# Retiming of the attention phase's DMA schedule: stores of normalised output and transposes of the high query halves move later in the per-group transfer list

A Trainium2 kernel in raw Bass, reviewed for correctness before it was run.

## The reference

~~~python
import numpy as np
import jax
import jax.numpy as jnp
def _softmax(x, axis=-1):
    return jax.nn.softmax(x, axis=axis)
def _gelu(x):
    return jax.nn.gelu(x, approximate=True)
def _silu(x):
    return jax.nn.silu(x)
def _sigmoid(x):
    return jax.nn.sigmoid(x)
def _layernorm(x, axis=-1, eps=1e-05):
    m = jnp.mean(x, axis=axis, keepdims=True)
    v = jnp.var(x, axis=axis, keepdims=True)
    return (x - m) / jnp.sqrt(v + eps)
def _scatter_add(tgt, idx, src, axis=0):
    return tgt.at[idx].add(src)
def _segment_sum(src, seg, n):
    return jax.ops.segment_sum(src, seg, n)
kernel_name = 'mk_seq_preln_d1_jaxref_r4_17151c'
def setup_inputs(seed: int=0):
    np.random.seed(seed)
    _w = jnp.asarray
    def _L0_attn_setup():
        import jax, jax.numpy as jnp
        import numpy as np
        DIM_MODEL = 512
        DQK = 64
        DV = 64
        NUM_HEADS = 32
        NUM_GROUPS = 8
        H_PER_G = NUM_HEADS // NUM_GROUPS
        ROPE_THETA = 10000.0
        RMS_EPS = 1e-06
        def _rope(x):
            d = x.shape[-1]
            s = x.shape[-2]
            inv_freq = 1.0 / ROPE_THETA ** (jnp.arange(0, d, 2, dtype=jnp.float32) / d)
            ang = jnp.arange(s, dtype=jnp.float32)[:, None] * inv_freq[None, :]
            cos, sin = (jnp.cos(ang), jnp.sin(ang))
            x1, x2 = (x[..., :d // 2], x[..., d // 2:])
            return jnp.concatenate([x1 * cos - x2 * sin, x2 * cos + x1 * sin], axis=-1)
        key = jax.random.key(seed)
        k1, k2, k3 = jax.random.split(key, 3)
        b, s = (2, 512)
        concat = NUM_HEADS * DQK + NUM_GROUPS * (DQK + DV)
        x = jax.random.normal(k1, (b, s, DIM_MODEL), dtype=jnp.float32)
        w_in = jax.random.normal(k2, (concat, DIM_MODEL), dtype=jnp.float32) * DIM_MODEL ** (-0.5)
        w_out = jax.random.normal(k3, (DIM_MODEL, NUM_HEADS * DV), dtype=jnp.float32) * (NUM_HEADS * DV) ** (-0.5)
        rms_w = jnp.ones((DIM_MODEL,), dtype=jnp.float32)
        return {'x': x, 'w_in': w_in, 'w_out': w_out, 'rms_w': rms_w}
    _L0_attn_in = _L0_attn_setup()
    def _L0_ffn_setup():
        import jax, jax.numpy as jnp
        import numpy as np
        D_MODEL = 512
        D_EXPERT = 2048
        EPS = 1e-08
        def ternary_quant(w):
            scale = jnp.mean(jnp.abs(w)) + EPS
            q = jnp.clip(jnp.round(w / scale), -1.0, 1.0) * scale
            return w + jax.lax.stop_gradient(q - w)
        key = jax.random.key(seed)
        k_x, k_up, k_gate, k_down = jax.random.split(key, 4)
        std_in = 1.0 / np.sqrt(D_MODEL)
        std_exp = 1.0 / np.sqrt(D_EXPERT)
        return {'x': jax.random.normal(k_x, (4, 512, D_MODEL), dtype=jnp.float32), 'W_up': jax.random.normal(k_up, (D_EXPERT, D_MODEL), dtype=jnp.float32) * std_in, 'W_gate': jax.random.normal(k_gate, (D_EXPERT, D_MODEL), dtype=jnp.float32) * std_in, 'W_down': jax.random.normal(k_down, (D_MODEL, D_EXPERT), dtype=jnp.float32) * std_exp}
    _L0_ffn_in = _L0_ffn_setup()
    _d = {'L0_attn_x': _L0_attn_in['x'], 'L0_attn_w_in': _L0_attn_in['w_in'], 'L0_attn_w_out': _L0_attn_in['w_out'], 'L0_attn_rms_w': _L0_attn_in['rms_w'], 'L0_ffn_W_up': _L0_ffn_in['W_up'], 'L0_ffn_W_gate': _L0_ffn_in['W_gate'], 'L0_ffn_W_down': _L0_ffn_in['W_down']}
    _x0 = _d['L0_attn_x']
    _d['L0_attn_x'] = jax.random.normal(jax.random.fold_in(jax.random.key(seed), 1), (1, 2048, 512), dtype=_x0.dtype)
    del _x0
    return _d
def reference(L0_attn_x, L0_attn_w_in, L0_attn_w_out, L0_attn_rms_w, L0_ffn_W_up, L0_ffn_W_gate, L0_ffn_W_down):
    def _L0_attn_ref(x, w_in, w_out, rms_w):
        import jax, jax.numpy as jnp
        import numpy as np
        DIM_MODEL = 512
        DQK = 64
        DV = 64
        NUM_HEADS = 32
        NUM_GROUPS = 8
        H_PER_G = NUM_HEADS // NUM_GROUPS
        ROPE_THETA = 10000.0
        RMS_EPS = 1e-06
        def _rope(x):
            d = x.shape[-1]
            s = x.shape[-2]
            inv_freq = 1.0 / ROPE_THETA ** (jnp.arange(0, d, 2, dtype=jnp.float32) / d)
            ang = jnp.arange(s, dtype=jnp.float32)[:, None] * inv_freq[None, :]
            cos, sin = (jnp.cos(ang), jnp.sin(ang))
            x1, x2 = (x[..., :d // 2], x[..., d // 2:])
            return jnp.concatenate([x1 * cos - x2 * sin, x2 * cos + x1 * sin], axis=-1)
        b, s, _ = x.shape
        y = x * jax.lax.rsqrt(jnp.mean(x * x, axis=-1, keepdims=True) + RMS_EPS) * rms_w
        y = jnp.einsum('bsm,cm->bsc', y, w_in)
        cq = NUM_HEADS * DQK
        ck = NUM_GROUPS * DQK
        q, k, v = (y[..., :cq], y[..., cq:cq + ck], y[..., cq + ck:])
        q = q.reshape(b, s, NUM_GROUPS, H_PER_G, DQK).transpose(0, 2, 3, 1, 4)
        k = k.reshape(b, s, NUM_GROUPS, DQK).transpose(0, 2, 1, 3)[:, :, None]
        v = v.reshape(b, s, NUM_GROUPS, DV).transpose(0, 2, 1, 3)[:, :, None]
        q = _rope(q)
        k = _rope(k)
        qk = jnp.einsum('bghsd,bgxpd->bghsp', q, k) * DQK ** (-0.5)
        causal = jnp.tril(jnp.ones((s, s), dtype=bool))
        qk = jnp.where(causal, qk, -jnp.inf)
        attn = jax.nn.softmax(qk, axis=-1)
        o = jnp.einsum('bghsp,bgxpd->bghsd', attn, v)
        o = o.transpose(0, 3, 1, 2, 4).reshape(b, s, NUM_HEADS * DV)
        y = jnp.einsum('bsc,mc->bsm', o, w_out)
        return x + y
    def _L0_ffn_ref(x, W_up, W_gate, W_down):
        import jax, jax.numpy as jnp
        import numpy as np
        D_MODEL = 512
        D_EXPERT = 2048
        EPS = 1e-08
        def ternary_quant(w):
            scale = jnp.mean(jnp.abs(w)) + EPS
            q = jnp.clip(jnp.round(w / scale), -1.0, 1.0) * scale
            return w + jax.lax.stop_gradient(q - w)
        wu = ternary_quant(W_up)
        wg = ternary_quant(W_gate)
        wd = ternary_quant(W_down)
        up = jnp.einsum('bsd,ed->bse', x, wu)
        gate = jnp.einsum('bsd,ed->bse', x, wg)
        hidden = jax.nn.silu(up) * gate
        return jnp.einsum('bse,de->bsd', hidden, wd)
    x = L0_attn_x
    x = x + _L0_attn_ref(_layernorm(x, axis=-1), L0_attn_w_in, L0_attn_w_out, L0_attn_rms_w)
    x = x + _L0_ffn_ref(_layernorm(x, axis=-1), L0_ffn_W_up, L0_ffn_W_gate, L0_ffn_W_down)
    return x
_drawn_inputs = setup_inputs
def setup_inputs(seed=0):
    import zlib
    import numpy as np
    out = dict(_drawn_inputs(seed))
    spreads = {'L0_attn_rms_w': (1.0, 0.6)}
    factors = {}
    for name, (base, spread) in spreads.items():
        noise = np.random.default_rng([zlib.crc32(name.encode()), seed]).standard_normal(out[name].shape)
        drawn = base * np.exp(spread * noise) if base else spread * noise
        out[name] = jnp.asarray(drawn.astype(out[name].dtype))
    for name, factor in factors.items():
        out[name] = (out[name] * factor).astype(out[name].dtype)
    return out
~~~

## The kernel before

This version passed the check below.

Parts that the change does not touch are left out, as marked.

~~~python
import math
from contextlib import ExitStack
import numpy as np
import concourse.bass as bass
from concourse import mybir
F32 = mybir.dt.float32
F16 = mybir.dt.float16
BF16 = mybir.dt.bfloat16
ALU = mybir.AluOpType
ACT = mybir.ActivationFunctionType
AX = mybir.AxisListType
P = 128
S = 2048
D = 512
KT = D // P
TT = S // P
DH = 64
GROUPS = 8
HG = 4
ROPED = (HG + 1) * DH
GC = ROPED + DH
C = HG * GROUPS * DH
CT = C // P
CHUNK = 512
TPC = CHUNK // P
NCH = S // CHUNK
E = 2048
ET = E // P
NW = D * E // P
NQ = 4
QC = C // NQ
QN = NW // NQ
LN_EPS = 1e-5
RMS_EPS = 1e-6
Q_EPS = 1e-8
W_SCALE = 256.0
QK_SCALE = 0.25
SCALE = DH ** -0.5 / QK_SCALE ** 2
VW = DH + 1 + DH + 1
VU = 2 * DH + 1
def normalise(nc, x, rms_w, resid_dram, yh, yl, ident, ahead):
    x_v = x[0].rearrange("(n p) d -> p n d", p=P)
    r_v = resid_dram.rearrange("(n p) d -> p n d", p=P)
    with ExitStack() as ctx:
        sb = lambda name, shape, dt: ctx.enter_context(nc.sbuf_tensor(name, shape, dt))
        sem = lambda name: ctx.enter_context(nc.semaphore(name))
# ... lines 47 to 59 left out
        pt = ctx.enter_context(nc.psum_tensor("n_pt", [P, TPC, KT, P], F32))
# ... lines 61 to 65 left out
        half_set = sem("n_half_set")
        stat = sem("n_stat")
        aggr = sem("n_aggr")
        var_ready = sem("n_var_ready")
        rstd_ready = sem("n_rstd_ready")
        ln_ready = sem("n_ln_ready")
        z_ready = sem("n_z_ready")
        ssq_ready = sem("n_ssq_ready")
        ms_ready = sem("n_ms_ready")
        rrms_ready = sem("n_rrms_ready")
        y_ready = sem("n_y_ready")
        yt_ready = sem("n_yt_ready")
        hi_ready = sem("n_hi_ready")
        lo_ready = sem("n_lo_ready")
        z_out = sem("n_z_out")
        block = ctx.enter_context(nc.Block())
        tiles = lambda b: slice(b * TPC, (b + 1) * TPC)
        @block.sync
        def _(sp):
            for c in range(NCH):
                if c:
                    sp.dma_start(xin[:, tiles(c), :], x_v[:, tiles(c), :]).then_inc(x_in[c], 16)
                else:
                    for t in range(TPC):
                        sp.dma_start(xin[:, t, :], x_v[:, t, :]).then_inc(x_first[t], 16)
                    sp.dma_start(ident[:, :], ahead[0][1]).then_inc(ident_in, 16)
                    sp.dma_start(rmsw[:, :], rms_w.rearrange("(a d) -> a d", a=1).to_broadcast([P, D]))\
                        .then_inc(rmsw_in, 16)
            for to, source in ahead[1:]:
                sp.dma_start(to, source).then_inc(ahead_in, 16)
            for b in range(NCH):
                sp.wait_ge(z_ready, TPC * (b + 1))
                sp.dma_start(r_v[:, tiles(b), :], xin[:, tiles(b), :]).then_inc(z_out, 16)
            sp.wait_ge(z_out, 16 * NCH)
            sp.wait_ge(ahead_in, 16 * (len(ahead) - 1))
        @block.vector
        def _(dve):
            nc.vector.memset(mhalf[:, :], -0.5).then_inc(half_set, 1)
            def statistics(b):
                if b:
                    dve.wait_ge(x_in[b], 16)
                for t in range(TPC):
                    if b == 0:
                        dve.wait_ge(x_first[t], 16)
                    nc.vector.bn_stats(stats[:, b % 2, t, :], xin[:, b * TPC + t, :]).then_inc(stat, 1)
                dve.wait_ge(stat, TPC * (b + 1))
                for t in range(TPC):
                    nc.vector.bn_aggr(mv[:, b % 2, t, :], stats[:, b % 2, t, :]).then_inc(aggr, 1)
                dve.wait_ge(aggr, TPC * (b + 1))
                nc.vector.tensor_scalar(veps[:, b % 2, :].unsqueeze(2), mv[:, b % 2, :, 1:2], LN_EPS, None,
                                        ALU.add).then_inc(var_ready, 1)
            def layer_norm(b):
                dve.wait_ge(rstd_ready, b + 1)
                if b >= 2:
                    dve.wait_ge(z_ready, TPC * (b - 1))
                    dve.wait_ge(ssq_ready, TPC * (b - 1))
                for t in range(TPC):
                    nc.vector.tensor_scalar(ln[:, b % 2, t, :], xin[:, b * TPC + t, :], mv[:, b % 2, t, 0:1],
                                            rstd[:, b % 2, t:t + 1], ALU.subtract, ALU.mult).then_inc(ln_ready, 1)
            statistics(0)
            layer_norm(0)
            dve.wait_ge(rmsw_in, 16)
            for b in range(NCH):
                if b < NCH - 1:
                    statistics(b + 1)
                dve.wait_ge(ln_ready, TPC * (b + 1))
                dve.wait_ge(rrms_ready, b + 1)
                for t in range(TPC):
                    if b:
                        dve.wait_ge(yt_ready, TPC * (b - 1) + t + 1)
                    nc.vector.scalar_tensor_tensor(y[:, t, :], ln[:, b % 2, t, :], rrms[:, b % 2, t:t + 1], rmsw[:, :],
                                                   ALU.mult, ALU.mult).then_inc(y_ready, 1)
                if b < NCH - 1:
                    layer_norm(b + 1)
                for t in range(TPC):
                    cols = slice((b * TPC + t) * P, (b * TPC + t + 1) * P)
                    dve.wait_ge(hi_ready, b * TPC + t + 1)
                    nc.vector.tensor_tensor(yl[:, :, cols], pt[:, t], yh[:, :, cols], ALU.subtract).then_inc(lo_ready, 1)
        @block.gpsimd
        def _(pool):
            def inverse_std(b):
                pool.wait_ge(var_ready, b + 1)
                nc.gpsimd.tensor_tensor(rstd[:, b % 2, :], veps[:, b % 2, :], mhalf[:, :], ALU.pow).then_inc(rstd_ready, 1)
            pool.wait_ge(half_set, 1)
            inverse_std(0)
            for b in range(NCH):
                pool.wait_ge(ssq_ready, TPC * (b + 1))
                nc.gpsimd.tensor_scalar(meps[:, b % 2, :], ssq[:, b % 2, :], 1.0 / D, RMS_EPS, ALU.mult,
                                        ALU.add).then_inc(ms_ready, 1)
                pool.wait_ge(ms_ready, b + 1)
                nc.gpsimd.tensor_tensor(rrms[:, b % 2, :], meps[:, b % 2, :], mhalf[:, :], ALU.pow).then_inc(rrms_ready, 1)
                if b < NCH - 1:
                    inverse_std(b + 1)
                pool.wait_ge(ln_ready, TPC * (b + 1))
                for t in range(TPC):
                    n = b * TPC + t
                    nc.gpsimd.tensor_tensor(xin[:, n, :], xin[:, n, :], ln[:, b % 2, t, :], ALU.add).then_inc(z_ready, 1)
        @block.scalar
        def _(act):
            def squares(b):
                for t in range(TPC):
                    n = b * TPC + t
                    act.wait_ge(ln_ready, n + 1)
                    if n >= 2:
                        act.wait_ge(ssq_ready, n - 1)
                    nc.scalar.activation(sq[:, n % 2, :], ln[:, b % 2, t, :], ACT.Square,
                                         accum_out=ssq[:, b % 2, t:t + 1]).then_inc(ssq_ready, 1)
            squares(0)
            for b in range(NCH):
                for t in range(TPC):
                    n = b * TPC + t
                    act.wait_ge(yt_ready, n + 1)
                    nc.scalar.activation(yh[:, :, n * P:(n + 1) * P], pt[:, t], ACT.Copy).then_inc(hi_ready, 1)
                if b < NCH - 1:
                    squares(b + 1)
        @block.tensor
        def _(pe):
            pe.wait_ge(ident_in, 16)
            for n in range(TT):
                pe.wait_ge(y_ready, n + 1)
                if n >= TPC:
                    pe.wait_ge(lo_ready, n - TPC + 1)
                for k in range(KT):
                    last = nc.tensor.transpose(pt[:, n % TPC, k, :], y[:, n % TPC, k * P:(k + 1) * P], ident[:, :])
                last.then_inc(yt_ready, 1)
UNITS = NCH * HG
KEY_TILES = [TPC * (u // HG + 1) for u in range(UNITS)]
FIRST_STEP = [sum(KEY_TILES[:u]) for u in range(UNITS + 1)]
STEPS = FIRST_STEP[UNITS]
PIECES = STEPS
PV_LAG = 7
RING = 10
SBANKS = 3
OUT_LAG = PV_LAG - 2
V_LAG = 1
LOW_LAG = 3
HI_LAG = 5
QK_LOW_LAG = 6
TILES_KEPT = 4
HEAD = 3
POOL_STEPS = [i for i in range(STEPS) if i % 2]
DVE_STEPS = [i for i in range(STEPS) if i not in POOL_STEPS]
DVE_HEAD, POOL_HEAD = (sum(i < HEAD for i in steps) for steps in (DVE_STEPS, POOL_STEPS))
def step_of(i):
    u = max(w for w in range(UNITS) if FIRST_STEP[w] <= i)
    return u, i - FIRST_STEP[u]
def first_query_tile(c, j):
    return max(0, j - TPC * c)
def score_bank(i):
    return i % SBANKS if i < STEPS - 1 else 1
def bank_before(i):
    return next(p for p in range(i - 1, i - 1 - 2 * SBANKS, -1) if score_bank(p % STEPS) == score_bank(i))
EXP_AHEAD = -min(bank_before(i) for i in range(SBANKS + 1))
def opening():
    idle = [(None, None, [])] * QK_LOW_LAG
    out = [(None, ("proj", 0, t), []) for t in range(TPC)] + idle
    out += [(None, ("proj", 0, TPC + i), [(0, 0, i)]) for i in range(KEY_TILES[0])]
    out += [(None, None, [(0, 1, i)]) for i in range(KEY_TILES[1])]
    return out
def slots():
    jobs = {}
    def place(slots, ahead, c):
        for t in range(TPC):
            jobs[slots[t * len(slots) // TPC]] = ("proj", ahead, TPC * c + t)
    first = FIRST_STEP
    place(range(first[2], first[5] - 2), 0, 2)
    place(range(first[6] + 4, first[9] - 1), 0, 3)
    place(range(first[10] + 2, first[13]), 1, 0)
    place(range(first[14], first[15] + 4), 1, 1)
    out = []
    for u in range(UNITS):
        n = KEY_TILES[u]
        ahead, w = divmod(u + 2, UNITS)
        m = KEY_TILES[w]
        for j in range(n):
            pieces = [(ahead, w, i) for i in range(m) if i * n // m == j]
            out.append((FIRST_STEP[u] + j, jobs.get(FIRST_STEP[u] + j), pieces))
    return out
OPENING = opening()
SLOTS = slots()
JOBS = [job for _, job, _ in SLOTS if job]
def side_work(part):
    return [item for _, job, pieces in part
            for item in [("piece", *p) for p in pieces[:1]] + ([job] if job else []) + [("piece", *p) for p in pieces[1:]]]
OPENING_SIDE = side_work(OPENING)
SLOTS_SIDE = side_work(SLOTS)
def side_of(part):
    return OPENING_SIDE if part is OPENING else SLOTS_SIDE
OPENING_JOBS = [job for _, job, _ in OPENING if job]
W_SPLIT = {FIRST_STEP[9] + 3 * kt: kt for kt in range(KT)}
def transfers():
    last_proj = {}
    for n, (_, job, _) in enumerate(SLOTS):
        if job:
            last_proj[job[1], job[2] // TPC] = n
    timed = [(FIRST_STEP[2] + 2, ("store", 3, -1))]
    timed += [(FIRST_STEP[HG * (c + 1)] + OUT_LAG + 4, ("store", c, 0)) for c in range(NCH - 1)]
    for (ahead, c), n in last_proj.items():
        for h in range(HG):
            before = UNITS * ahead + HG * (c - 2) + h
            free = FIRST_STEP[before + 1] + 1
            timed.append((max(n + QK_LOW_LAG + 1, free), ("hh", c, h, ahead)))
        timed.append((n + QK_LOW_LAG + 1.5, ("k", c, 0, ahead)))
    for u in range(UNITS):
        ahead = int(u == 0)
        timed.append((FIRST_STEP[(u - 1) % UNITS] + 1.5, ("lm", *divmod(u, HG), ahead)))
    wrapped = [(n - STEPS, (*item[:3], item[3] - 1)) if n >= STEPS else (n, item) for n, item in timed]
    return [item for _, item in sorted(wrapped, key=lambda e: e[0])]
TRANSFERS = transfers()
def slot(part, n):
    return part[n] if 0 <= n < len(part) else (None, None, [])
def attention(nc, w_in_t, w_out_t, attn_dram, yh, yl, ident, consts, cos, sin, wraw, raw):
    w_v = w_in_t.rearrange("g (k p) n -> p g k n", p=P)
    out_v = attn_dram.rearrange("(c t p) (g d) -> p c t g d", p=P, c=NCH, g=GROUPS)
    with ExitStack() as ctx:
        sb = lambda name, shape, dt: ctx.enter_context(nc.sbuf_tensor(name, shape, dt))
        sem = lambda name: ctx.enter_context(nc.semaphore(name))
        ident16, big, mask_kq, mask_qk = (consts[:, i, :] for i in range(4))
        wh = sb("wh", [P, KT, GC], F16)
        wl = sb("wl", [P, KT, GC], F16)
        proj = sb("proj", [P, TILES_KEPT, ROPED], F32)
        rope_a = sb("rope_a", [P, TILES_KEPT, HG + 1, DH], F32)
        rope_b = sb("rope_b", [P, TILES_KEPT, HG + 1, DH], F32)
        qk_hi = sb("qk_hi", [P, 2, HG + 1, TPC, 2, DH], F16)
        qk_lo = sb("qk_lo", [P, 2, HG + 1, TPC, 2, DH], F16)
        k_hl = sb("k_hl", [P, 2, S], F16)
        k_h1 = sb("k_h1", [P, 2, S], F16)
        v = sb("v", [P, 2, TT, VW], F16)
        q_hh = sb("q_hh", [P, 2, HG, CHUNK], F16)
        q_lm = sb("q_lm", [P, 2, HG, CHUNK], F16)
        mpart = sb("mpart", [P, 2, TPC, NCH], F32)
        p32 = sb("p32", [P, RING, CHUNK], F32)
        pl = sb("pl", [P, RING, CHUNK], F16)
        osb = sb("osb", [P, 2, TPC, VU], F32)
        osum = sb("osum", [P, 2, TPC, DH], F32)
        rden = sb("rden", [P, 2, TPC], F32)
        onorm = sb("onorm", [P, 2, TPC, HG, DH], F32)
        credit = sb("credit", [P, 16], F32)
        ps = ctx.enter_context(nc.psum_tensor("a_ps", [P, 8, 512], F32))
        p_high = p32[:, :, :].bitcast(BF16).rearrange("p n (c two) -> p n c two", two=2)[:, :, :, 1]
        sbank = lambda i: ps[:, score_bank(i), :]
        side_bank = lambda part, item: ps[:, 3 + side_of(part).index(item) % 3, :]
        obank = ps[:, 6:8, :]
        o_read = obank[:, :, 0:2 * VW].rearrange("p a (t w) -> p a t w", w=VW)[:, :, :, 0:VU]
        w_out_in = sem("w_out_in")
        ones_set = sem("ones_set")
        rows_set = sem("rows_set")
        w_loaded = sem("w_loaded")
        w_high = sem("w_high")
        w_low = sem("w_low")
        misc_ready = sem("misc_ready")
        proj_out = sem("proj_out")
        rope_parts = sem("rope_parts")
        v_high = sem("v_high")
        v_low = sem("v_low")
        roped_ready = sem("roped_ready")
        qk_high = sem("qk_high")
        qk_low = sem("qk_low")
        hh_in = [[sem(f"hh_in{b}{h}") for h in range(HG)] for b in range(2)]
        lm_in = [[sem(f"lm_in{b}{h}") for h in range(HG)] for b in range(2)]
        k_in = [sem(f"k_in{c}") for c in range(NCH)]
        scores_ready = sem("scores_ready")
        maxs_ready = sem("maxs_ready")
        maxs_used = sem("maxs_used")
        m_ready = sem("m_ready")
        exp_done = sem("exp_done")
        low_dve = sem("low_dve")
        low_pool = sem("low_pool")
        pv_done = sem("pv_done")
        o_out = sem("o_out")
        o_sum = sem("o_sum")
        o_rden = sem("o_rden")
        o_norm = sem("o_norm")
        o_stored = [sem(f"o_stored{i}") for i in range(2)]
        block = ctx.enter_context(nc.Block())
        def wait_low(eng, g, i):
            if i in POOL_STEPS:
                eng.wait_ge(low_pool, g * len(POOL_STEPS) + POOL_STEPS.index(i) + 1)
            else:
                eng.wait_ge(low_dve, g * len(DVE_STEPS) + DVE_STEPS.index(i) + 1)
        @block.sync
        def _(sp):
            load_w = lambda g: sp.dma_start(wraw[:, :, :], w_v[:, g])\
                .then_inc(w_loaded, 16)
            sp.dma_start(raw.rearrange("p (k n) -> p k n", n=D), w_out_t.rearrange("(k p) n -> p k n", p=P))\
                .then_inc(w_out_in, 16)
            sp.wait_ge(rows_set, 3)
            def query_high(g, c, h, ahead):
                gg = g + ahead
                sp.wait_ge(qk_high, gg * TT + TPC * (c + 1))
                if (before := UNITS * ahead + HG * (c - 2) + h) >= 0:
                    sp.wait_ge(exp_done, g * STEPS + FIRST_STEP[before + 1] + EXP_AHEAD)
                sp.dma_start_transpose(q_hh[:, c % 2, h, :].rearrange("p (t q) -> p t q", t=TPC),
                                       qk_hi[:, c % 2, h].rearrange("p t a d -> p (t a d)")).then_inc(hh_in[c % 2][h], 16)
            def query_low(g, c, h, ahead):
                gg = g + ahead
                sp.wait_ge(qk_low, gg * TT + TPC * (c + 1) + TILES_KEPT)
                sp.wait_ge(m_ready, gg * UNITS + HG * c + h + 1)
                if (before := UNITS * ahead + HG * (c - 2) + h) >= 0:
                    sp.wait_ge(exp_done, g * STEPS + FIRST_STEP[before + 1] + EXP_AHEAD)
                sp.dma_start_transpose(q_lm[:, c % 2, h, :].rearrange("p (t q) -> p t q", t=TPC),
                                       qk_lo[:, c % 2, h].rearrange("p t a d -> p (t a d)")).then_inc(lm_in[c % 2][h], 16)
            def keys(g, c, _, ahead):
                gg, side = g + ahead, (g + ahead) % 2
                sp.wait_ge(qk_high, gg * TT + TPC * (c + 1))
                sp.wait_ge(qk_low, gg * TT + TPC * (c + 1) + TILES_KEPT)
                for to, source in ((k_h1, qk_hi), (k_hl, qk_lo)):
                    sp.dma_start_transpose(to[:, side, c * CHUNK:(c + 1) * CHUNK].rearrange("p (t q) -> p t q", t=TPC),
                                           source[:, c % 2, HG].rearrange("p t a d -> p (t a d)")).then_inc(k_in[c], 16)
            def store(g, c, behind):
                if g + behind >= 0:
                    sp.wait_ge(o_norm, (g + behind) * UNITS + HG * (c + 1) + 2)
                    sp.dma_start(out_v[:, c, :, g + behind, :], onorm[:, c % 2].rearrange("p t h d -> p t (h d)"))\
                        .then_inc(o_stored[c % 2], 16)
            for h in range(HG):
                query_high(0, 0, h, 0)
            keys(0, 0, 0, 0)
            query_low(0, 0, 0, 0)
            for h in range(HG - 1):
                query_high(0, 1, h, 0)
            keys(0, 1, 0, 0)
            for g in range(GROUPS):
                sp.wait_ge(w_low, (g + 1) * KT)
                load_w(g + 1)
                sp.wait_ge(exp_done, g * STEPS + EXP_AHEAD)
                for kind, c, *arg in TRANSFERS:
                    {"store": store, "hh": query_high, "lm": query_low, "k": keys}[kind](g, c, *arg)
            store(GROUPS, 3, -1)
            sp.wait_ge(w_loaded, 16 * (GROUPS + 1))
            sp.wait_ge(w_out_in, 16)
            for s in o_stored:
                sp.wait_ge(s, 16 * NCH // 2 * GROUPS + 16)
            for c in range(2):
                for h in range(HG):
                    sp.wait_ge(hh_in[c][h], 16 * 2 * GROUPS + (16 if c == 0 or h < HG - 1 else 0))
                    sp.wait_ge(lm_in[c][h], 16 * 2 * GROUPS + (16 if c == 0 and h == 0 else 0))
            for c in range(NCH):
                sp.wait_ge(k_in[c], 32 * GROUPS + (32 if c < 2 else 0))
        @block.tensor
        def _(pe):
            pe.wait_ge(ones_set, 2)
            def group(g, par, part):
                def side_read(kind, ahead, *arg):
                    if kind == "piece":
                        pe.wait_ge(maxs_used, (g + ahead) * PIECES + FIRST_STEP[arg[0]] + arg[1] + 1)
                    else:
                        pe.wait_ge(proj_out, (g + ahead) * TT + arg[0] + 1)
                        pe.wait_ge(v_low, (g + ahead) * TT + arg[0] + 1)
                def take_bank(*item):
                    r = side_of(part).index(item)
                    if r >= 3:
                        side_read(*side_of(part)[r - 3])
                    elif part is SLOTS:
                        side_read("piece", 0, 1, KEY_TILES[1] - 1)
                    return side_bank(part, item)
                def project(ahead, t):
                    if t == 0:
                        pe.wait_ge(w_low, (g + ahead + 1) * KT)
                    bank = take_bank("proj", ahead, t)
                    tok = slice(t * P, (t + 1) * P)
                    passes = [(yh, wh), (yh, wl), (yl, wh)]
                    for kt in range(KT):
                        for n, (a, b) in enumerate(passes):
                            last = nc.tensor.matmul(bank[:, 0:GC], a[:, kt, tok], b[:, kt, :],
                                                    start=(kt == 0 and n == 0), stop=(kt == KT - 1 and n == 2))
                    last.then_inc(misc_ready, 1)
                def max_piece(ahead, u, i):
                    c, h = divmod(u, HG)
                    t, kk = divmod(i, c + 1)
                    if i == 0:
                        pe.wait_ge(hh_in[c % 2][h], 16 * (2 * (g + ahead) + c // 2 + 1))
                        if h == 0:
                            pe.wait_ge(k_in[c], 32 * (g + ahead + 1))
                    bank = take_bank("piece", ahead, u, i)
                    width = CHUNK if kk < c else (t + 1) * P
                    last = nc.tensor.matmul(bank[:, 0:width], q_hh[:, c % 2, h, t * P:(t + 1) * P],
                                            k_hl[:, par ^ ahead, kk * CHUNK:kk * CHUNK + width], start=True, stop=(kk < c))
                    if kk == c:
                        last = nc.tensor.matmul(bank[:, width - P:width], big, mask_qk, start=False, stop=True)
                    last.then_inc(maxs_ready, 1)
                def scores(i, ahead=0):
                    gg, side = g + ahead, par ^ ahead
                    u, j = step_of(i)
                    c, h = divmod(u, HG)
                    if j == 0:
                        pe.wait_ge(lm_in[c % 2][h], 16 * (2 * gg + c // 2 + 1))
                    pe.wait_ge(exp_done, gg * STEPS + bank_before(i) + 1 + EXP_AHEAD)
                    r = first_query_tile(c, j)
                    diag = j >= TPC * c
                    keys = slice(j * P, (j + 1) * P)
                    out = sbank(i)[:, r * P:CHUNK]
                    nc.tensor.matmul(out, k_hl[:, side, keys], q_hh[:, c % 2, h, r * P:CHUNK], start=True, stop=False)
                    last = nc.tensor.matmul(out, k_h1[:, side, keys], q_lm[:, c % 2, h, r * P:CHUNK],
                                            start=False, stop=not diag)
                    if diag:
                        last = nc.tensor.matmul(sbank(i)[:, r * P:(r + 1) * P], big, mask_kq, start=False, stop=True)
                    last.then_inc(scores_ready, 1)
                def values(i):
                    u, j = step_of(i)
                    c = u // HG
                    if j == 0:
                        pe.wait_ge(o_out, g * UNITS + u + 1)
                    pe.wait_ge(exp_done, g * STEPS + i + 1 + EXP_AHEAD)
                    wait_low(pe, g, i)
                    for t in range(first_query_tile(c, j), TPC):
# ... lines 471 to 476 left out
                for step, job, pieces in part:
# ... lines 478 to 481 left out
                    used = step - PV_LAG if step is not None else -1
                    starts_unit = used in FIRST_STEP
                    if used >= 0 and not starts_unit:
                        values(used)
# ... lines 486 to 491 left out
                if part is SLOTS:
                    for i in range(STEPS - PV_LAG, STEPS):
                        if i >= STEPS - HEAD:
                            scores(i - (STEPS - HEAD), ahead=1)
                        values(i)
                else:
# ... lines 498 to 504 left out
        def _(act):
            act.wait_ge(ones_set, 2)
            def group(g, par, part):
# ... lines 508 to 512 left out
                def exps(i, ahead=0):
                    gg = g + ahead
                    u, j = step_of(i)
                    r = first_query_tile(u // HG, j)
                    act.wait_ge(scores_ready, gg * STEPS + i + 1)
                    if i >= RING or ahead:
                        act.wait_ge(pv_done, gg * STEPS + i - RING + 1)
                    nc.scalar.activation(p32[:, i % RING, r * P:CHUNK], sbank(i)[:, r * P:CHUNK], ACT.Exp,
                                         scale=SCALE).then_inc(exp_done, 1)
# ... lines 522 to 543 left out
                def unit_out(u):
                    act.wait_ge(pv_done, g * STEPS + FIRST_STEP[u + 1])
                    act.wait_ge(o_norm, g * UNITS + u + 1)
                    nc.scalar.activation(osb[:, u % 2].rearrange("p (a t) w -> p a t w", a=2), o_read,
                                         ACT.Copy).then_inc(o_out, 1)
# ... lines 549 to 552 left out
                for n in range(len(part) + 1):
# ... lines 554 to 559 left out
                    if step is not None:
                        if step >= HEAD:
                            exps(step)
                        if step in W_SPLIT:
                            weights_high(1, W_SPLIT[step])
                    if step is not None and step - OUT_LAG in FIRST_STEP[1:]:
                        unit_out(FIRST_STEP.index(step - OUT_LAG) - 1)
                for i in range(HEAD):
                    exps(i, ahead=int(part is SLOTS))
                if part is SLOTS:
                    unit_out(UNITS - 1)
            group(0, 0, OPENING)
            with act.Fori(0, GROUPS // 2) as pair:
# ... lines 573 to 575 left out
        def _(dve):
# ... lines 577 to 581 left out
            def group(g, par, part):
# ... lines 583 to 586 left out
                def low_part(i, ahead=0):
                    u, j = step_of(i)
                    r = first_query_tile(u // HG, j)
                    cols = slice(r * P, CHUNK)
                    dve.wait_ge(exp_done, (g + ahead) * STEPS + i + 1 + EXP_AHEAD)
                    nc.vector.tensor_tensor(pl[:, i % RING, cols], p32[:, i % RING, cols], p_high[:, i % RING, cols],
                                            ALU.subtract).then_inc(low_dve, 1)
                def reduce_piece(ahead, u, i):
                    gg, (c, h), n = g + ahead, divmod(u, HG), FIRST_STEP[u] + i
                    t, kk = divmod(i, c + 1)
                    width = CHUNK if kk < c else (t + 1) * P
# ... lines 598 to 614 left out
                def unit_reciprocal(u):
                    dve.wait_ge(o_out, g * UNITS + u + 1 + 1)
                    nc.vector.reciprocal(rden[:, u % 2, :].unsqueeze(2), osb[:, u % 2, :, DH:DH + 1])\
                        .then_inc(o_rden, 1)
# ... lines 619 to 621 left out
                for n in range(len(part) + LOW_LAG):
# ... lines 623 to 632 left out
                    step = slot(part, n - 2)[0]
                    if step is not None and step - OUT_LAG in FIRST_STEP[1:]:
                        unit_reciprocal(FIRST_STEP.index(step - OUT_LAG) - 1)
                for i in DVE_STEPS[:DVE_HEAD]:
                    low_part(i, ahead=int(part is SLOTS))
                if part is SLOTS:
                    unit_reciprocal(UNITS - 1)
            group(0, 0, OPENING)
            with dve.Fori(0, GROUPS // 2) as pair:
# ... lines 642 to 644 left out
        def _(pool):
# ... lines 646 to 649 left out
            def group(g, par, part):
                def low_part(i, ahead=0):
                    u, j = step_of(i)
                    r = first_query_tile(u // HG, j)
                    cols = slice(r * P, CHUNK)
                    pool.wait_ge(exp_done, (g + ahead) * STEPS + i + 1 + EXP_AHEAD)
                    nc.gpsimd.tensor_tensor(pl[:, i % RING, cols], p32[:, i % RING, cols], p_high[:, i % RING, cols],
                                            ALU.subtract).then_inc(low_pool, 1)
# ... lines 658 to 681 left out
                def unit_normalise(u):
                    c, h = divmod(u, HG)
                    pool.wait_ge(o_out, g * UNITS + u + 1 + 1)
                    nc.gpsimd.tensor_tensor(osum[:, u % 2], osb[:, u % 2, :, 0:DH], osb[:, u % 2, :, DH + 1:VU],
                                            ALU.add).then_inc(o_sum, 1)
                    pool.wait_ge(o_sum, g * UNITS + u + 1)
                    pool.wait_ge(o_rden, g * UNITS + u + 1)
                    if h == 0:
                        pool.wait_ge(o_stored[c % 2], g * (16 * NCH // 2) + 16 * (c // 2 + 1))
# ... lines 691 to 693 left out
                for n in range(len(part) + 2):
# ... lines 695 to 697 left out
                    if step is not None:
                        if step in POOL_STEPS[POOL_HEAD:]:
                            low_part(step)
                        if step - OUT_LAG in FIRST_STEP[1:]:
                            unit_normalise(FIRST_STEP.index(step - OUT_LAG) - 1)
                    if job := slot(part, n - 1)[1]:
                        rope_sum(*job[1:])
                    if job := slot(part, n - QK_LOW_LAG)[1]:
                        qk_low_part(*job[1:])
                for i in POOL_STEPS[:POOL_HEAD]:
                    low_part(i, ahead=int(part is SLOTS))
                if part is SLOTS:
                    unit_normalise(UNITS - 1)
            group(0, 0, OPENING)
            with pool.Fori(0, GROUPS // 2) as pair:
                for par in range(2):
                    group(pair * 2 + par, par, SLOTS)
def output_projection(nc, raw, ffn_t, ident, attn_dram, resid_dram, tern, scale, x2, xh, xl):
# ... lines 716 to 718 left out
    with ExitStack() as ctx:
        sb = lambda name, shape, dt: ctx.enter_context(nc.sbuf_tensor(name, shape, dt))
        sem = lambda name: ctx.enter_context(nc.semaphore(name))
# ... lines 722 to 738 left out
        ps = ctx.enter_context(nc.psum_tensor("p_ps", [P, 8, 512], F32))
# ... lines 740 to 774 left out
        COMPARED = [[[], [0], [1, 2], [3]], [[4], [5], [6], [7]]]
# ... lines 776 to 818 left out
        def _(pe):
            def turn(n, q, free=True):
                pe.wait_ge(att_in[q], 16 * n + 16)
                if free:
                    pe.wait_ge(t_low, NQ * (n - 1) + q + 1)
                for k in range(4):
# ... lines 825 to 835 left out
            for q in range(NQ):
                turn(0, q, free=False)
            for q in range(NQ):
                pe.wait_ge(raw_used, 2 * q + 2)
# ... lines 840 to 979 left out
def feed_forward(nc, tern, scale, x2, xh, xl, out):
# ... lines 981 to 984 left out
    with ExitStack() as ctx:
        sb = lambda name, shape, dt: ctx.enter_context(nc.sbuf_tensor(name, shape, dt))
        sem = lambda name: ctx.enter_context(nc.semaphore(name))
# ... lines 988 to 990 left out
        hid = sb("f_hid", [P, 2, CHUNK], F32)
        hh = sb("f_hh", [P, ET, CHUNK], F16)
        hl = sb("f_hl", [P, ET, CHUNK], F16)
        ps = ctx.enter_context(nc.psum_tensor("f_ps", [P, 8, 512], F32))
# ... lines 995 to 1015 left out
        def _(pe):
# ... lines 1017 to 1027 left out
            def chunk(c, full):
# ... lines 1029 to 1033 left out
                for t in range(TPC):
                    pe.wait_ge(res_ready, c * TPC + t + 1)
                    for e in range(ET):
                        for h in (hh, hl):
                            last = nc.tensor.matmul(dbank(t), h[:, e, t * P:(t + 1) * P], down[:, e, :],
                                                    start=(e == 0 and h is hh), stop=(e == ET - 1 and h is hl))
                    last.then_inc(down_ready, 1)
            up_and_gate(0, 0)
# ... lines 1042 to 1054 left out
        def _(dve):
# ... lines 1056 to 1064 left out
            def high(c, e):
                dve.wait_ge(hid_ready, c * ET + e + 3)
                nc.vector.tensor_copy(hh[:, e, :], hid[:, e % 2, :]).then_inc(h_high, 1)
            def result(c, t):
                i = c * TPC + t
# ... lines 1070 to 1088 left out
        def _(pool):
            with pool.Fori(0, NCH) as c:
                for e in range(ET):
                    pool.wait_ge(h_high, c * ET + e + 1)
                    nc.gpsimd.tensor_tensor(hl[:, e, :], hid[:, e % 2, :], hh[:, e, :], ALU.subtract).then_inc(h_low, 1)
def build(nc, x, w_in_t, w_out_t, rms_w, ffn_t, cos_dram, sin_dram, ident_dram, half_consts, out):
    resid = nc.dram_tensor("resid_scratch", (S, D), F32, kind="Internal").ap()
    attn = nc.dram_tensor("attn_scratch", (S, C), F32, kind="Internal").ap()
    with nc.sbuf_tensor("raw", [P, NW], F32) as raw, nc.sbuf_tensor("ident_sb", [P, P], F32) as ident:
        with ExitStack() as ctx:
            sb = lambda name, shape, dt: ctx.enter_context(nc.sbuf_tensor(name, shape, dt))
# ... lines 1100 to 1112 left out
        with ExitStack() as ctx:
            sb = lambda name, shape, dt: ctx.enter_context(nc.sbuf_tensor(name, shape, dt))
# ... lines 1115 to 1130 left out
def kernel(L0_attn_x, L0_attn_w_in, L0_attn_w_out, L0_attn_rms_w, L0_ffn_W_up, L0_ffn_W_gate, L0_ffn_W_down):
# ... lines 1132 to 1147 left out
    args = [nc.dram_tensor(n, a.shape, mybir.dt.from_np(a.dtype), kind="ExternalInput").ap() for n, a in arrays.items()]
    out = nc.dram_tensor("out", (1, S, D), F32, kind="ExternalOutput").ap()
# ... lines 1150 to 1152 left out
~~~

## The change

The SP queue issues every transpose and store of a group in the order that `transfers()` computes. The change spreads the four high-query transposes of a chunk out. Each one is issued about eight steps before the unit whose max pieces first read it, rather than all four right after the projection. The output stores also move a little later, so that urgent transposes do not queue behind them or behind waits on `o_norm`.

~~~diff
--- before.py
+++ after.py
@@ -257,15 +257,17 @@
     last_proj = {}
     for n, (_, job, _) in enumerate(SLOTS):
         if job:
             last_proj[job[1], job[2] // TPC] = n
-    timed = [(FIRST_STEP[2] + 2, ("store", 3, -1))]
-    timed += [(FIRST_STEP[HG * (c + 1)] + OUT_LAG + 4, ("store", c, 0)) for c in range(NCH - 1)]
+    timed = [(FIRST_STEP[4] - 2, ("store", 3, -1))]
+    timed += [(FIRST_STEP[HG * (c + 1) + 1] + 4, ("store", c, 0)) for c in range(NCH - 1)]
     for (ahead, c), n in last_proj.items():
         for h in range(HG):
             before = UNITS * ahead + HG * (c - 2) + h
             free = FIRST_STEP[before + 1] + 1
-            timed.append((max(n + QK_LOW_LAG + 1, free), ("hh", c, h, ahead)))
+            wanted = UNITS * ahead + HG * c + h - 2
+            wanted = STEPS * (wanted // UNITS) + FIRST_STEP[wanted % UNITS]
+            timed.append((max(n + QK_LOW_LAG + 1, free, wanted - 8), ("hh", c, h, ahead)))
         timed.append((n + QK_LOW_LAG + 1.5, ("k", c, 0, ahead)))
     for u in range(UNITS):
         ahead = int(u == 0)
         timed.append((FIRST_STEP[(u - 1) % UNITS] + 1.5, ("lm", *divmod(u, HG), ahead)))
~~~

## The check

The check is the build for the chip, then a run in the instruction-level simulator with its race detector on. The run must end, and the outputs must be finite and agree with the reference within bounds. The ways it can end:

A. it passes
B. a data race: two accesses to the same memory (SBUF, PSUM or DRAM) that nothing orders, a PSUM bank conflict among them
C. a semaphore race: a wait that different increments can meet, or an increment or clear that is not ordered with a wait and can change what the wait sees
D. deadlock or hang: instructions wait on each other for ever, whether the build finds the cycle, the simulator stops, or the run times out
E. NaN or inf turns up in an output or on the way
F. wrong values: finite, but they differ from the reference by more than the check allows
G. a read of memory that was never written or still holds another tile's data, or an access out of bounds
H. the build refuses the kernel: no space, an operand or instruction that the hardware rules do not allow, or a check of the builder such as low-precision accumulation
I. the chip stops the program with an error

## The review, before the run

**Schedule in numbers.** `FIRST_STEP` is 0, 4, 8, 12, 16, 24, 32, 40, 48, 60, 72, 84, 96, 112, 128, 144, 160. The last projection slots are 18 for (0,2), 53 for (0,3), 102 for (1,0) and 143 for (1,1). The new `hh` times are:
- (0,2): 25, 32, 40, 52
- (0,3): 64, 76, 88, 104
- (1,0): 120, 136, 152, 156
- (1,1): 160, 164, 168, 176

**Wrapping, the least trusted place.** Items with `n >= STEPS` become `(n - STEPS, ... ahead - 1)`. Before the change the (1,1) times were 150, 150, 150, 161, so only h = 3 wrapped. Now all four heads wrap, to 0, 4, 8 and 16 with ahead = 0.

The prologue still matches the old wrap: `for h in range(HG - 1): query_high(0, 1, h, 0)`. In group 0 the list therefore issues `query_high(0, 1, h, 0)` a second time for h = 0, 1, 2. It uses the same destination `q_hh[:, 1, h, :]` and the same semaphore `hh_in[1][h]`.

**What orders the two transposes.** In the second call, `before = HG * (1 - 2) + h` is negative, so the `exp_done` wait is skipped. Only `qk_high >= 8` remains, and that is already met. Between the two issues SP waits on `qk_low >= 12`, `w_low >= 4` and `exp_done >= 4`. The last is evidently the initial credit, since `EXP_AHEAD` = 4.

For h = 1 and 2 it also waits on `m_ready` for chunk-0 units. None of these follows from completion of the first transpose. The Trainium skill ("DMA: Bandwidth & Descriptors") says that DMAs on one queue are not ordered without a wait on the completion semaphore. This is an unordered write after write on `q_hh[1][0..2]`.

**Against the reader.** PE's `max_piece` for unit 4 runs at step 8 and waits `hh_in[1][0] >= 16`. The prologue copy alone meets that, so the second copy may write while PE reads.

**Counts afterwards.** `hh_in[1][0]` reaches 16 from the prologue, 32 from the duplicate, and 48 after chunk 3 of group 0. PE's wait for (0, c=3) is 32, already met before the chunk-3 transpose is issued. PE's wait for (1, c=1) is 48, already met before group 1's transpose. Every later wait on heads 0–2 of odd chunks is one DMA behind. The two DMAs in flight on one semaphore also make the wait for 16 ambiguous, which is the semaphore form of the same fault.

**Why it would not hang.** The final wait for `hh_in[1][h < 3]` is 16·16 + 16 = 272. The new total is one prologue plus two per group, 17·16 = 272. `hh_in[1][3]` gets 256 against 256, and `hh_in[0][h]` gets 272 against 272.

**Values.** The duplicate writes the same bytes, and later transposes are issued several steps before use. Finite and even correct numbers are likely in the simulator's timing, so ordering is what fails.

**Checked and found safe.**
- Steady-state overwrite of `q_hh[1][h]` at ahead = 0: the group-start wait `exp_done >= g * STEPS + EXP_AHEAD` covers units 12–15 of the previous group.
- Stores move to 14, 28, 64 and 116. The pool needs them at 29 (c=1), 65 (c=2), 117 (c=3) and step 9 of the next group (c=0).
- `store` waits on `o_norm` are met by units normalised at steps 21, 53 and 101, and by the previous group's tail. There is no cycle.
- SP order against PE: hh(2,h) at 25, 32, 40, 52 against need at 32, 40, 48, 60, and hh(3,h) at 64 against 72. The `lm` items queued before them need only earlier pieces, earlier `qk_low` parts and earlier exps.
- `qk_hi` reuse by time: chunk (0,2)'s last read is placed at 52 and the next writer's projection starts at 74. The others are 104/128, 156/168 and 176/196. The writers' waits are not shown.
- Shapes, dtypes, PSUM banks and capacity are unchanged.

**Which report comes first.** The duplicate for h = 0 is issued before `lm(0,1)`, which PE needs for scores(4), so the write conflict precedes PE's wait at step 8. A semaphore report is the main rival.

A 0.04, B 0.57, C 0.28, D 0.04, E 0.01, F 0.03, G 0.02, H 0.005, I 0.005

Forecast: B

## The result

The version failed with a data race.

~~~text
RaceCondition: Single-core race (core 0)
WRITE(q_hh) without proper synchronization with prior op WRITE(q_hh) that updates hh_in10 to 16, but this WRITE only waited on hh_in10 >= 0. Both are SDMA packets (numbered per (queue, engine) ring, over the whole run, in the order their producers registered them): prior is packets on HWDGE queue of SP (qSPDynamicHW) engines 0,1,2,3,4,5,6,7,8,9,10,11,12,13,14,15 (#25 on engine 0); current is packets on HWDGE queue of SP (qSPDynamicHW) engines 0,1,2,3,4,5,6,7,8,9,10,11,12,13,14,15 (#31 on engine 0): the two DMAs spray these bytes over their engines differently (or the simulator does not know wh [cut]
Prior Instruction I-481 :  SP DmaTransposeAnt wait:S[qk_high]>=8 out=[dt.float16@q_hh_set+2048:[[4096, 128], [128, 4], [1, 128]]] in=[dt.float16@qk_hi_set+2560:[[5120, 128], [1, 512]]] tile_src_rows=16 tile_src_cols=128  update:S[hh_in10]+=16
Current Instruction I-494 :  SP DmaTransposeAnt wait:S[qk_high]>=8 out=[dt.float16@q_hh_set+2048:[[4096, 128], [128, 4], [1, 128]]] in=[dt.float16@qk_hi_set+2560:[[5120, 128], [1, 512]]] tile_src_rows=16 tile_src_cols=128  update:S[hh_in10]+=16
~~~

## The repair

A later version passed the same check. Against the failing version:

~~~diff
--- before.py
+++ after.py
@@ -373,39 +373,42 @@
                 sp.wait_ge(qk_low, gg * TT + TPC * (c + 1) + TILES_KEPT)
                 for to, source in ((k_h1, qk_hi), (k_hl, qk_lo)):
                     sp.dma_start_transpose(to[:, side, c * CHUNK:(c + 1) * CHUNK].rearrange("p (t q) -> p t q", t=TPC),
                                            source[:, c % 2, HG].rearrange("p t a d -> p (t a d)")).then_inc(k_in[c], 16)
             def store(g, c, behind):
                 if g + behind >= 0:
                     sp.wait_ge(o_norm, (g + behind) * UNITS + HG * (c + 1) + 2)
                     sp.dma_start(out_v[:, c, :, g + behind, :], onorm[:, c % 2].rearrange("p t h d -> p t (h d)"))\
                         .then_inc(o_stored[c % 2], 16)
+            query_high(0, 0, 0, 0)
+            keys(0, 0, 0, 0)
+            query_high(0, 0, 1, 0)
+            query_low(0, 0, 0, 0)
+            for h in range(2, HG):
+                query_high(0, 0, h, 0)
+            keys(0, 1, 0, 0)
             for h in range(HG):
-                query_high(0, 0, h, 0)
-            keys(0, 0, 0, 0)
-            query_low(0, 0, 0, 0)
-            for h in range(HG - 1):
-                query_high(0, 1, h, 0)
-            keys(0, 1, 0, 0)
+                if ("hh", 1, h, 1) in TRANSFERS:
+                    query_high(0, 1, h, 0)
             for g in range(GROUPS):
                 sp.wait_ge(w_low, (g + 1) * KT)
                 load_w(g + 1)
                 sp.wait_ge(exp_done, g * STEPS + EXP_AHEAD)
                 for kind, c, *arg in TRANSFERS:
                     {"store": store, "hh": query_high, "lm": query_low, "k": keys}[kind](g, c, *arg)
             store(GROUPS, 3, -1)
             sp.wait_ge(w_loaded, 16 * (GROUPS + 1))
             sp.wait_ge(w_out_in, 16)
             for s in o_stored:
                 sp.wait_ge(s, 16 * NCH // 2 * GROUPS + 16)
             for c in range(2):
                 for h in range(HG):
-                    sp.wait_ge(hh_in[c][h], 16 * 2 * GROUPS + (16 if c == 0 or h < HG - 1 else 0))
+                    sp.wait_ge(hh_in[c][h], 16 * 2 * GROUPS + (16 if ("hh", c, h, 1) in TRANSFERS else 0))
                     sp.wait_ge(lm_in[c][h], 16 * 2 * GROUPS + (16 if c == 0 and h == 0 else 0))
             for c in range(NCH):
                 sp.wait_ge(k_in[c], 32 * GROUPS + (32 if c < 2 else 0))
         @block.tensor
         def _(pe):
             pe.wait_ge(ones_set, 2)
             def group(g, par, part):
                 def side_read(kind, ahead, *arg):
                     if kind == "piece":
~~~

## Which parts matter

Each of these was run through the same check:

- only the part of the repair at lines 382 to 388 (from `for h in range(HG):`) of the failing version: deadlocked ("DeadlockException: Deadlock detected! / simulate(): machine quiescent with 5 timeline(s) still parked — deadlock: /   core 0 I-13747: parked on SemWait { wait: SyncWait { sync_type: semaphore, id: 97, ant_name: Some("barrier_Pool_Activation_PE_DVE_SP_release"), wait_mode: sem_ge_imm, wait_value: Some(1), wait_reg: None }, receive_overhead_ns: 4 }")
- only the part of the repair at lines 402 to 402 (from `sp.wait_ge(hh_in[c][h], 16 * 2 * GROUPS + (16 if c == 0 or h < HG - 1 `) of the failing version: failed with a data race, as before

## Why

**The fault.** The new term in `transfers()`, `max(n + QK_LOW_LAG + 1, free, wanted - 8)`, moves the high-query transposes of chunk (1, 1). Its last projection is at slot 143, so the old times were 150, 150, 150 and 161. Now `wanted` is 168, 172, 176 and 184, and the times become 160, 164, 168 and 176.

With `STEPS` = 160, `wrapped` turns every item with `n >= STEPS` into one at `n - STEPS` with `item[3] - 1`. Before the change only h = 3 wrapped. After it all four heads do, at 0, 4, 8 and 16 with ahead = 0. Each group now issues its own chunk-1 transposes.

The prologue was left matching the old split: `for h in range(HG - 1): query_high(0, 1, h, 0)`. In group 0, heads 0, 1 and 2 of chunk 1 are therefore transposed twice.

**How the message arises.** SP issues `query_high(0, 1, 0, 0)` in the prologue. It waits `qk_high >= 8`, writes `q_hh[:, 1, 0]` (offset 2048) and adds 16 to `hh_in[1][0]`. This is I-481.

SP then issues heads 1 and 2 and `keys(0, 1, 0, 0)`, waits on `w_low`, loads weights, and waits `exp_done >= EXP_AHEAD`. The first entry of the sorted list is `("hh", 1, 0, 0)` at time 0, the same call. `before` is -4, so only `qk_high >= 8` is waited on, which was met long before. This is I-494, with the same output, input and semaphore.

Nothing SP waits on in between depends on the first transpose having landed, hence "only waited on hh_in10 >= 0". By the same reading heads 1 and 2 are also doubled. The report names head 0 only.

**The extra increments.** `hh_in[1][0]` reaches 32 from two copies of chunk 1. PE's wait of 32 for chunk 3 of group 0 is then met before chunk 3's transpose, and every later wait on heads 0–2 of odd chunks is one DMA early. The race report stopped the run before this could show.

**The repair.** The line that removes the race is `if ("hh", 1, h, 1) in TRANSFERS:` around the prologue call. No such entry exists now, so the prologue issues none of the three, and each transpose and increment happens once. That is a cure, since the surplus increments go as well.

The prologue hunk alone deadlocked, and the count shows why. SP's closing wait stands after its loop over `GROUPS` and still asks 16·16 + 16 = 272 of `hh_in[1][0]`. The holder would be a transpose earlier in SP's code, but all 16 have been issued, giving 256. SP would never pass that wait, and the engines that finished would park at the block's end barrier, which fits the barrier release semaphore that the message names. SP's own parked wait is not printed.

The changed closing wait drops those three targets to 256 and leaves the others as they were. Alone it still fails with the same race, so it is bookkeeping that the cure requires.

**Not involved.** The retimed stores play no part in the reported pair. The reordering of `keys`, `query_low` and `query_high` for chunk 0 sits in the same hunk and was not run apart. By the code it neither removes a duplicate nor changes a count. Deleting the old prologue loop and lowering the closing wait would be a smaller repair (not run).

**Not settled.** No run shows what values the failing version would have produced without the race detector.

## On a chip

Harm is possible on a chip. The Trainium skill ("DMA: Bandwidth & Descriptors") says that one queue does not order two DMAs and that two in flight on one semaphore can fill a wait early, and by the code's counts PE's later waits on `hh_in[1][0..2]` are one transpose early, so a late transpose would let PE read a stale `q_hh`. The doubled write itself copies the same source bytes and is probably harmless in value; no run on hardware is shown.

## The review in hindsight

The forecast was right. The deciding step was to work out the list times in numbers and carry them through `wrapped`: "Now all four heads wrap, to 0, 4, 8 and 16 with ahead = 0." Setting that against the unchanged `for h in range(HG - 1): query_high(0, 1, h, 0)` gave the duplicate. Reading `query_high` with a negative `before` then showed that no completion wait stands between the two writes. The tool's pair is the one named: chunk 1, head 0, on `hh_in[1][0]`.

The count under "Why it would not hang" also held up. It made the closing wait of 272 equal to one prologue transpose plus two per group, so without the prologue's 16 the wait is not met. The run of the prologue hunk alone deadlocked, as that count implies once the duplicate is gone.

The semaphore race was rightly kept as the rival, since the same duplicate puts a second increment on each of those three semaphores with no completion wait between the two. What put B first was the order of events: the second write is issued before any PE wait that the surplus increment would spoil.

## What to carry to other kernels

When a computed schedule wraps work across a loop boundary, check the hand-written prologue and the closing waits against it after any change of timing. An item that moves from the iteration before its use into the iteration of its use must leave the prologue or be skipped in the first iteration, and its closing count must match the number of copies then issued; here fixing only the prologue deadlocked and fixing only the count left the race. A second DMA that writes the same bytes must be ordered after the first one's completion, for example by a wait, directly or through an engine that did, for the first one's full completion count; being on the same queue is not enough.
